# A change to a kernel

A Trainium2 kernel in raw Bass. Each change is traced through the code before it is run; then its result is given, and at the end why.

## The inputs

From the reference program:

~~~python
kernel_name = 'mk_gnn_preln_d4_gnn_r8_634df8'
~~~

The reference program's inputs, by name, type and shape:

~~~text
x: float32 [6250, 64]
src: int32 [200000]
dst: int32 [200000]
edge_attr_48: float32 [200000, 48]
edge_attr_64: float32 [200000, 64]
edge_type_16: int32 [200000]
L0_gnn_W_shared: float32 [64, 64]
L0_gnn_W_attn: float32 [1, 192]
L0_gnn_W_rel: float32 [16, 64, 64]
L2_gnn_W1: float32 [64, 128]
L2_gnn_b1: float32 [128]
L2_gnn_W2: float32 [128, 64]
L2_gnn_b2: float32 [64]
L2_gnn_W3: float32 [64, 128]
L2_gnn_b3: float32 [128]
L2_gnn_W4: float32 [128, 64]
L2_gnn_b4: float32 [64]
L3_gnn_u: float32 [64, 32]
L3_gnn_W1: float32 [144, 128]
L3_gnn_b1: float32 [128]
L3_gnn_W2: float32 [128, 128]
L3_gnn_b2: float32 [128]
L3_gnn_W3: float32 [128, 64]
L3_gnn_b3: float32 [64]
~~~

## The kernel

This version passes the check below. Parts that the changes do not touch are left out, as marked.

~~~python
import concourse.bass as bass
from concourse import mybir
from contextlib import ExitStack, contextmanager
N = 6250
E = 200000
D = 64
D48 = 48
R = 16
HID = 128
P = 128
BT = 4
NB = -(-N // (BT * P))
NT = NB * BT
NP = NT * P
NROW = NP + P
PAD_NODE = N + 50
K = 4
K3 = 2 * K
NC = -(-E // (P * K)) * K
ROUNDS = NC // K
# ... lines 21 to 28 left out
GN = 16
NG = -(-N // GN)
CG = 6
# ... lines 32 to 34 left out
NH = -(-NG // HG)
COUNT_MAX = 16.0
RING = 64
LO_RING = 32
LAG = 3
AHEAD = 13
TG = P // GN
# ... lines 42 to 64 left out
assert SB_REST * SB_K == E - NSB * SB and NSB == NG // TG and NSB % 3 == 0 and CAP < FRONT
assert PIECES == AHEAD_Z + 4 * (NG // TG) and FULL - PIECES * 8 == 2
assert 2 * HI - 1 == SRC_T and HI == A_SPLIT
assert NG == ROUNDS and NH % 2 == 1 and LO_RING == TG * K and K * AHEAD - RING == 5 * K - LO_RING
class Chain:
# ... lines 70 to 72 left out
    def also(self, ins):
        ins.then_inc(self.sem, 1)
        self.k += 1
    def link(self, ins):
        ins.then_inc(self.sem, 1)
        self.k += 1
        at = self.base + self.k
        self.eng.wait_ge(self.sem, at if self.i is None else self.i * self.per + at)
    @contextmanager
    def over(self, trips, per):
        self.base, self.k = self.base + self.k, 0
        with self.eng.Fori(0, trips) as i:
            self.i, self.per = i, per
            yield i
        assert self.k == per, (self.k, per)
        self.base, self.i, self.k = self.base + per * trips, None, 0
def build(nc, A, out):
    f32, f16, bf16, i32, i16, f8 = mybir.dt.float32, mybir.dt.float16, mybir.dt.bfloat16, mybir.dt.int32, mybir.dt.int16, mybir.dt.float8e4
    ALU, ACT, AX = mybir.AluOpType, mybir.ActivationFunctionType, mybir.AxisListType
    ctx = ExitStack()
    with ctx:
# ... lines 94 to 101 left out
        x_table = dram("x_table", [NP, D])
# ... lines 103 to 106 left out
        adjacency = dram("adjacency", [-(-NG // TG) * 2 * P * TG, HW])
# ... lines 108 to 111 left out
        ident16 = sb("ident16", [P, P], f16)
        before = sb("before", [P, P])
# ... lines 114 to 136 left out
        hid_T = sb("hid_T", [HID, NP])
# ... lines 138 to 141 left out
        early = [hid_T[:, q * NCT:(q + 1) * NCT] for q in range(4)]
# ... lines 143 to 151 left out
        key_tabs = [arena[:, q * (NCT // 2):(q + 1) * (NCT // 2)].bitcast(f16) for q in range(4)]
        key16 = {"src": key_tabs[0:2], "dst": key_tabs[2:4]}
        pair_key, minus_group, lo_key = key_tabs[0:3]
        at = 4 * (NCT // 2)
# ... lines 156 to 158 left out
        weights = [arena[:, at + q * CG * 2 * GN:at + (q + 1) * CG * 2 * GN].rearrange("p (c f) -> p c f", c=CG) for q in range(2)]
        at += 2 * CG * 2 * GN
        bucket_hot = [arena[:, at + q * BLK * NBK // 2:at + (q + 1) * BLK * NBK // 2].bitcast(f16).rearrange("p (k b) -> p k b", b=NBK) for q in range(2)]
        at += BLK * NBK
        bucket_sum2 = [arena[:, at + q * BLK // 2 * NBK // 2:at + (q + 1) * BLK // 2 * NBK // 2].bitcast(f16).rearrange("p (k b) -> p k b", b=NBK) for q in range(2)]
        at += BLK // 2 * NBK
        bucket_sum4 = [arena[:, at + q * BLK // 4 * NBK // 2:at + (q + 1) * BLK // 4 * NBK // 2].bitcast(f16).rearrange("p (k b) -> p k b", b=NBK) for q in range(2)]
        at += BLK // 4 * NBK
        lo_in = arena[:, at:at + TG * K]
        assert at + TG * K + 7 * WL // 2 <= 3 * ROWS_W
        arena_last = arena[:, 3 * ROWS_W - 7 * WL // 2:3 * ROWS_W]
        key_tabs_last = arena[:, 3 * (NCT // 2):4 * (NCT // 2)]
        at = 4 * (NCT // 2) + 4 * 8 * D
# ... lines 172 to 176 left out
        assert at + K * P <= 3 * ROWS_W
# ... lines 178 to 182 left out
        early_rows = [(block, k0, n, t[:, 0:n * WL // 2].bitcast(bf16).rearrange("p (k w) -> p k w", w=WL)) for block, k0, n, t in early_space]
# ... lines 184 to 197 left out
        comb3 = [ld_all[:, (K3 + k) * W3:(K3 + k + 1) * W3] for k in range(K3)]
        same3 = [ld_all[:, 2 * K3 * W3 + k * P:2 * K3 * W3 + (k + 1) * P] for k in range(K3)]
        l3_targets = sb("l3_targets", [P, K3], i32)
        work = sb("work", [P, 1824])
        hT2 = [work[:, q * 2 * P:(q + 1) * 2 * P] for q in range(2)]
        sum_rows = work[0:2 * GN, 0:TG * TW].rearrange("p (q w) -> p q w", w=TW)
        half_sums = [bank[6][0:2 * GN, 0:4 * TW], bank[7][0:2 * GN, 0:4 * TW]]
        rank_out, held_out = bank[2][:, 0:BLK * NBK], bank[2][:, BLK * NBK:(BLK + 1) * NBK]
        vT, xs = work[0:D, 512:1024], work[:, 1024:1536]
        stg = work[:, 1536:1792].rearrange("p (t d) -> p t d", d=D)
        XW = D + D48
        mlp_in = [arena[:, q * BT * XW:(q + 1) * BT * XW].rearrange("p (t d) -> p t d", d=XW) for q in range(2)]
        mlp_T, mlp_h1, mlp_h2 = (arena[:, 1024 + q * 512:1536 + q * 512] for q in range(3))
        assert 2 * BT * XW <= 1024
        width = lambda b: min(BT, SRC_T - b * BT)
        split_steps = 3 * (NSB - EARLY - 1)
        def step_piece(step):
            return step * (2 * NH * 6) // split_steps
        step_at = {step_piece(step): step for step in range(split_steps)}
        assert split_steps < 2 * NH * 6
        n_cols = (NSB + 1) * SB_K
        l3_pos = sb("l3_pos", [P, n_cols], i32)
        l3_key = sb("l3_key", [P, n_cols], f16)
        l3_bucket = work[:, 1024:1024 + n_cols // 2].bitcast(f16)
        assert 1024 + n_cols // 2 <= 1824
        l3_rank = sb("l3_rank", [P, SB_K])
        l3_held = sb("l3_held", [P, NBK], f16)
        l3_over = sb("l3_over", [P, NBK + 1])
        tri16, ones16 = sb("tri16", [P, P], f16), sb("ones16", [P, P], f16)
        io49 = sb("io49", [P, NBK], f16)
        ones = sb("ones", [P, P])
        twice = sb("twice", [P, D])
        count_key = sb("count_key", [P, HI * GN], i16)
        io256 = sb("io256", [P, 2 * P], f16)
        io16 = sb("io16", [P, GN])
        is_group = sb("is_group", [P, 4])
        minus_base = sb("minus_base", [P, NG])
        group_first, group_past = sb("group_first", [P, 4]), sb("group_past", [P, 4])
        first_chunk, last_chunk = sb("first_chunk", [P, 4]), sb("last_chunk", [P, 4])
        first_chunk_i = sb("first_chunk_i", [P, 4], i32)
        starts = sb("starts", [1, 4 * P], i32)
        verdict = sb("verdict", [P, 4])
        flags = sb("flags", [1, 2], i32)
        minus_max = sb("minus_max", [P, 1])
        over_sum = sb("over_sum", [P, 1])
        ring = ld_all[:, 0:RING * (TW + 1)].rearrange("p (c w) -> p c w", w=TW + 1)
        at = RING * (TW + 1)
        over = ld_all[:, at:at + 2 * NG]
        at += 2 * NG
        count_words = ld_all[:, at:at + 2 * HW]
        count_stage = count_words.bitcast(f8)
        at += 2 * HW
        over_junk = ld_all[:, at:at + GW // 2].bitcast(f16)
        at += GW // 2
        assert at + 14 * WL // 2 <= 2 * NT * D
        at = RING // 2 * (TW + 1)
        rel_stage = [ld_all[:, at + i * R * TW:at + (i + 1) * R * TW].rearrange("p (r d) -> p r d", r=R) for i in range(2)]
        assert 2 * R * TW <= at
        at, pair_hot, pair_in = 0, [], []
        for q in range(2):
            pair_hot.append(hid_T[:, at:at + CG * HI * GN // 2].bitcast(f16).rearrange("p (c f) -> p c f", c=CG))
# ... lines 259 to 266 stand in the diff
        a_half = [t.bitcast(f8).rearrange("p (g f) -> p g f", g=HG) for t in half_words]
        SORTED_W = CAPC * WL // 2
        sorted_in = [t.bitcast(bf16).rearrange("p (k w) -> p k w", w=WL)
                     for t in (ld_all[:, 0:SORTED_W], ld_all[:, SORTED_W:2 * SORTED_W], rel_and_z[:, 0:SORTED_W])]
        node_hot = [hid_T[:, q * CAPC * P // 2:(q + 1) * CAPC * P // 2].bitcast(bf16).rearrange("p (k f) -> p k f", f=P) for q in range(2)]
        node_keys = [sb(f"node_key{q}", [P, CAPC - DVE_HOTS]) for q in range(2)]
        top2 = work[:, 0:2 * D].rearrange("p (m d) -> p m d", d=D)
        scale_row, unscale, diag = work[:, 2 * D:3 * D], work[:, 3 * D:4 * D], work[:, 4 * D:4 * D + P]
        feature_top, feature_inv = sb("feature_top", [P, 1]), sb("feature_inv", [P, 1])
        S = {}
        SETUP = {"padded": 1, "h_ready": 2, "v_sd_ready": 3, "idx_cast": 4, "dst_ready": 7, "chunks_ready": 8, "verdict_ready": 9, "flag1_ready": 10}
        LATE = {"dense0": 1, "dense1": 2, "sums_wanted": 3}
        def s(name):
            if name not in S:
                S[name] = sem(name)
            return S[name]
        block = ctx.enter_context(nc.Block())
        col1 = lambda v: v.rearrange("(k a) -> k a", a=1)
        small = [(w_shared[:, 0:D], A["L0_gnn_W_shared"]), (w_shared[:, D:2 * D], A["L0_gnn_W_shared"]), (w_attn[:], A["L0_gnn_W_attn"].rearrange("a (k o) -> o (a k)", o=D)),
                 (w_rel[0:D, :, :], A["L0_gnn_W_rel"].rearrange("r i o -> i r o")),
                 (w_rel[D:2 * D, :, :], A["L0_gnn_W_rel"].rearrange("r i o -> i r o")),
                 (g_w1[:], A["L2_gnn_W1"]), (g_w2[:], A["L2_gnn_W2"]), (g_w3[:], A["L2_gnn_W3"]), (g_w4[:], A["L2_gnn_W4"]),
                 (g_b1[:], col1(A["L2_gnn_b1"])), (g_b3[:], col1(A["L2_gnn_b3"])),
                 (g_b2[:], A["L2_gnn_b2"].partition_broadcast(P)), (g_b4[:], A["L2_gnn_b4"].partition_broadcast(P)),
                 (m_w1[:], A["L3_gnn_W1"][0:D + D48, :]),
                 (m_w1u[:], A["L3_gnn_W1"][D + D48:D + D48 + 32, :]), (m_u[:], A["L3_gnn_u"][0:1, :].rearrange("a k -> k a")),
                 (m_w2[:], A["L3_gnn_W2"]), (m_w3[:], A["L3_gnn_W3"]),
                 (m_b1[:], col1(A["L3_gnn_b1"])), (m_b2[:], col1(A["L3_gnn_b2"])), (m_b3[:], A["L3_gnn_b3"].partition_broadcast(P))]
        def he_piece(c0, n):
            return A["edge_attr_64"][c0 * P:(c0 + n) * P, :].rearrange("(c p) d -> p c d", p=P)
        NODE_TAIL = N - (N // P) * P
        WHOLE = N // P
        def zero_table(eng, table, width, signal):
            flat = table.rearrange("(p a) d -> p (a d)", p=P)
            total, at, n = (NROW // P) * width, 0, 0
            while at < total:
                w = min(848, total - at)
                eng.dma_start(flat[:, at:at + w], zeros[:, 0:w]).then_inc(signal, 16)
                at, n = at + w, n + 1
            return n
        def node_rows(table):
            return table[0:NP, :].rearrange("(t p) d -> p t d", p=P)
        PASSES = [("l0", 2 * D + 1, "dst")] + [(f"agg{j}", D, "dst") for j in range(6)] + [("l3", D48 + 1, "src")]
        FAMILY = ["l0"] + ["agg"] * 6 + ["l3"]
        BEFORE = [0] + list(range(6)) + [0]
        DEPTH = [K] * 7 + [K3]
        COUNT = [NC] * 7 + [NC3]
        ROW_BANKS = [(0, 1)] * 7 + [(0, 1, 4, 5)]
        def sums(j):
            name = PASSES[j][0]
            return l0_sums if name == "l0" else l3_sums if name == "l3" else agg_sums[j % 2]
        def loads(j, k):
            per = {"l0": 3, "l3": 2, "agg": 1}[FAMILY[j]]
            return per * (BEFORE[j] * 2 + k // 2 + 1)
        @block.sync
        def _(sp):
            sp.wait_ge(s("setup"), SETUP["padded"])
            sp.dma_start(x[:, 0:WHOLE, :], A["x"][0:WHOLE * P, :].rearrange("(t p) d -> p t d", p=P)).then_inc(s("x_loaded"), 16)
            sp.dma_start(x[0:NODE_TAIL, WHOLE, :], A["x"][WHOLE * P:N, :]).then_inc(s("x_loaded"), 16)
            for n, name in enumerate(("src", "dst", "edge_type_16")):
                a, at = A[name], idx_stage[n]
# ... lines 328 to 335 left out
            def he_load(piece, q):
                sp.dma_start(he[q], A["edge_attr_64"][bass.ds(piece * (8 * P), 8 * P), :].rearrange("(c p) d -> p c d", p=P)).then_inc(s(f"he_loaded{q}"), 16)
            for n in range(4):
                he_load(n, n)
            def early_load(n):
                block, k0, cols, _ = early_rows[n]
                sp.dma_start(early_in[:, 0:cols * D48].rearrange("p (k d) -> p k d", d=D48),
                             A["edge_attr_48"][block * SB:(block + 1) * SB, :].rearrange("(p k) d -> p k d", k=SB_K)[:, k0:k0 + cols, :]).then_inc(s("x_loaded"), 16)
# ... lines 344 to 358 left out
            def zero_fill(at, w):
                sp.dma_start(flat_sorted[:, bass.ds(at, w)], zeros[:, 0:w // 2].bitcast(bf16)).then_inc(s("sorted_zeroed"), 16)
            def move_half(tile, half, n=4):
                sp.wait_ge(s("tile_copied"), tile * 2 + (half + 3))
                at = bass.ds(tile, 1)
# ... lines 364 to 382 left out
            for n in range((NG // TG) * 3, ZERO_DMAS):
# ... lines 384 to 387 left out
            LAST = NG // TG
            with sp.If(flag1):
# ... lines 390 to 407 left out
                move_half(LAST, 1, NG % TG - 4)
# ... lines 409 to 445 left out
            def l3_edges(r, k):
                sp.wait_ge(s("l3_comb_done"), r * K3 + (k + K))
                sp.dma_start(raw3_all[:, k:k + K, 0:D48], A["edge_attr_48"][bass.ds((r * K3 + k) * P, K * P), :].rearrange("(c p) d -> p c d", p=P)) \
# ... lines 449 to 471 left out
            for a in range(6):
# ... lines 473 to 480 left out
                with sp.If(flag2):
                    def half(at, side, used):
                        n = min(HG, NG - at * HG)
# ... lines 484 to 487 left out
                    coming = [(m, side, 2 * (NH * a + m) + side + 1) for m in range(0 if a == 0 else 1, NH) for side in range(2)]
                    if a < 5:
                        coming += [(0, side, 2 * NH * (a + 1) + side + 1) for side in range(2)]
                    for at, side, used in coming:
# ... lines 492 to 508 left out
            assert N - (NB - 1) * BT * P < P
# ... lines 510 to 529 left out
        def _(pool):
# ... lines 531 to 537 left out
            ch.link(pool.iota(discard_row[:], pattern=[[0, 1]], base=NP, channel_multiplier=1, allow_small_or_imprecise_dtypes=True))
            exact = dict(allow_small_or_imprecise_dtypes=True)
            ch.link(pool.memset(ones[:], 1.0))
            ch.link(pool.memset(minus_max[:], -COUNT_MAX))
            ch.link(pool.iota(count_key[:], pattern=[[1, HI * GN]], base=1, channel_multiplier=0, **exact))
            ch.link(pool.iota(io256[:], pattern=[[1, 2 * P]], base=1, channel_multiplier=0, **exact))
            ch.link(pool.iota(io16[:], pattern=[[1, GN]], base=0, channel_multiplier=0, **exact))
            ch.link(pool.iota(minus_base[:], pattern=[[-GN, NG]], base=0, channel_multiplier=0, **exact))
# ... lines 546 to 580 left out
            for n, (block, k0, cols, rows) in enumerate(early_rows):
# ... lines 582 to 590 left out
            for block, k0, cols, rows in early_rows:
                ins = pool.tensor_copy(rows[:, :, KEY:WL], l3_key[:, block * SB_K + k0:block * SB_K + k0 + cols].unsqueeze(2))
# ... lines 593 to 597 left out
            with pool.If(flag1):
                pool.wait_ge(s("ring_ready"), 1)
                for r in range(ROUNDS):
# ... lines 601 to 611 left out
                for block, k0, cols, rows in early_rows:
                    pool.wait_ge(s("l3_pos_ready"), block + 1)
                    pool.sem_inc(s("turn"), 1)
                    for k in range(cols):
                        at = block * SB_K + k0 + k
# ... lines 617 to 646 left out
        def _(act):
# ... lines 648 to 651 left out
            act.sem_inc(s("counts_read"), 1)
# ... lines 653 to 660 left out
            def edge_round(j, r, k0, count=None):
# ... lines 662 to 665 left out
                dma_free = r * 16 + b * ROUNDS * 16
                for k in range(K if name != "l3" else 0):
                    act.wait_ge(s(f"{fam}_gathered{k}"), dma_free)
                    act.copy(gather_idx[k][:], idx[:, bass.ds(k0 + k, 1)]).then_inc(s(f"{fam}_gather_idx"), 1)
                for k in range(n):
                    act.wait_ge(s(f"{fam}_scattered{k}"), dma_free)
                    if name != "l3":
                        act.copy(scatter_idx[k][:], dst_first[:, bass.ds(k0 + k, 1)])
                    act.wait_ge(s(f"{fam}_comb_done"), k0 + (k + 1 + b * NC + n))
# ... lines 675 to 680 left out
            def store_counts(b, q):
# ... lines 682 to 690 left out
                act.activation(over_junk[:, 0:w0], b0[:, 0:w0], ACT.Relu, bias=minus_max[:], accum_out=over[:, bass.ds(g * 2, 1)])
                act.activation(over_junk[:, w0:GW], b1[:, 0:GW - w0], ACT.Relu, bias=minus_max[:],
                               accum_out=over[:, bass.ds(g * 2 + 1, 1)]).then_inc(s("counts_read"), 1)
                act.wait_ge(s("counts_read"), g + 2)
                act.dma_start(adjacency_row[:, bass.ds(b, 1), q, :, :], count_words.rearrange("p (a o f) -> p a o f", a=1, o=2)).then_inc(s("counts_stored"), 16)
# ... lines 696 to 714 left out
            with act.If(flag1):
# ... lines 716 to 719 left out
                with act.Fori(0, NG // TG) as b:
# ... lines 721 to 724 left out
                for g in range(NG // TG * TG, NG):
                    if g % TG == 3:
                        tile_copy(NG // TG, g + 1, 0)
                    store_counts(g // TG, g % TG)
                tile_copy(NG // TG, NG, 1, NG % TG - 4)
                act.wait_ge(s("counts_stored"), NG * 16)
# ... lines 731 to 802 left out
            def dense(n, bias):
                m0 = n * NB
                def stage(b):
                    act.copy(stg[:], G[:, bass.ds(b * BT, BT), :]).then_inc(s("dense_staged"), 1)
# ... lines 807 to 840 left out
            with act.If(flag2):
                for t in range(NBK):
# ... lines 843 to 850 left out
                    for k in range(CAPC - DVE_HOTS):
                        ins = act.activation(hots[:, k, :], io256[:, 0:P], ACT.Abs, bias=node_keys[t % 2][:, k:k + 1], scale=-1.0)
# ... lines 853 to 868 left out
        def _(v):
# ... lines 870 to 872 left out
            fast = Chain(v, s("dve_fast_chain"))
# ... lines 874 to 958 left out
            link(v.tensor_scalar(last_chunk[:], last_chunk[:], CG - 0.5, None, ALU.is_gt))
            link(v.tensor_reduce(verdict[:, 2:3], last_chunk[:], axis=AX.X, op=ALU.add))
            link(v.scalar_tensor_tensor(last_chunk[:], group_first[:], -float(K) / GN, first_chunk[:], ALU.mult, ALU.add))
            link(v.tensor_scalar(first_chunk[:], last_chunk[:], K * (LAG + 1) - CG + 0.5, None, ALU.is_gt))
# ... lines 963 to 984 left out
            link(v.scalar_tensor_tensor(lo_key, src_f[:], 1.0, low_f, ALU.add, ALU.subtract))
# ... lines 986 to 998 left out
            def edge_round(j, i):
# ... lines 1000 to 1004 left out
                def same_rows(k):
                    v.wait_ge(s(f"{fam}_key_row"), c1[k])
                    v.wait_ge(s(f"{fam}_comb_done"), c1[k])
                    key = tab[:, bass.ds(i * n + k, 1)]
                    row = bank[banks[k % len(banks)]][:, 0:P]
                    ins = v.tensor_scalar(same3[k] if name == "l3" else same[k], row, key, None, ALU.is_equal)
                    if name == "l3":
                        v.wait_ge(s("l3_same_ready"), c1[k] + (len(banks) - 2))
                        ins = v.scalar_tensor_tensor(scratch[k % 2], row, key, before[:],
                                                     ALU.is_equal, ALU.mult, accum_out=dup3[:, k:k + 1])
                    ins.then_inc(s(f"{fam}_same_ready"), 1)
                def message(k):
                    v.wait_ge(s(f"l0_gathered{k}"), i * 16 + 16)
                    v.scalar_tensor_tensor(raw[k][:, TW + 1:2 * D + 2], raw[k][:, 0:1].to_broadcast([P, D]), z[:, bass.ds(i * K + k, 1)],
                                           raw[k][:, 1:TW], ALU.add, ALU.mult).then_inc(s("message_ready"), 1)
                def targets(k):
                    part = slice(k - K + 1, k + 1)
                    keys = src_f[:, bass.ds(i * n + (k - K + 1), K)]
# ... lines 1023 to 1049 left out
            def edge_pass(j):
                with v.Fori(0, ROUNDS) as i:
                    edge_round(j, i)
                sum_tables(j)
            def first_uses():
# ... lines 1055 to 1065 left out
                with v.Fori(0, ROUNDS) as i:
                    for k in range(K):
                        v.wait_ge(s("dup_row"), i * K + k + 1)
                        col = bass.ds(i * K + k, 1)
                        v.wait_ge(s("dup_done"), i * K + k + 3)
                        v.scalar_tensor_tensor(scratch[k % 2], bank[k][:, 0:P], dst_f[:, col], before[:],
                                               ALU.is_equal, ALU.mult, accum_out=dup_dst[:, col]).then_inc(s("dup_done"), 1)
# ... lines 1073 to 1078 left out
            def split_less(n, half):
                v.wait_ge(s("split_top"), 2 * n + half + 1)
                for top, cols in split_bank:
                    ins = v.tensor_tensor(ea_flat[n % 3][:, cols], ea_flat[n % 3][:, cols], top, ALU.subtract)
# ... lines 1083 to 1088 left out
                                     apply_absolute_value=True))
                link(v.tensor_copy(top2[:, 1, :], top2[:, 0, :]))
                v.sem_inc(s("split_ready"), 1)
                v.wait_ge(s("scale_mm"), 2 * a + 1)
                link(v.tensor_reduce(feature_top[:], bank[7][:, 0:P], axis=AX.X, op=ALU.max))
                power_of_two(feature_top[:])
                link(v.tensor_scalar(feature_top[:], feature_top[:], 2.0 ** -14, None, ALU.mult))
                link(v.tensor_scalar(unscale[:], twice[:], feature_top[:], None, ALU.mult))
                link(v.reciprocal(feature_inv[:], feature_top[:]))
                link(v.tensor_scalar(diag[:], ident[:], feature_inv[:], None, ALU.mult))
                v.sem_inc(s("split_ready"), 1)
                v.wait_ge(s("scale_mm"), 2 * a + 2)
                link(v.tensor_copy(scale_row[:], bank[7][:, 0:D]))
                scaled = G[:, 0:SRC_T, :]
                link(v.tensor_tensor(scaled, U[:, 0:SRC_T, :], scale_row[:].unsqueeze(1).to_broadcast([P, SRC_T, D]), ALU.mult))
                link(v.tensor_copy(x16[:, :, 0:D], scaled))
                link(v.tensor_tensor(x16[:, :, D:2 * D], scaled, x16[:, :, 0:D], ALU.subtract))
                link(v.memset(G[:, SRC_T:NT, :], 0))
                v.sem_inc(s("split_ready"), 1)
            def agg(a):
                with v.If(flag2):
                    chains.append(fast)
                    split_rows(a)
                    for i in range(2 * NH):
                        m, slot, n = 2 * NH * a + i, i // 2 % 2, min(HG, NG - i // 2 * HG) * GN
                        if i % 2:
                            v.wait_ge(s("half_mm"), m + 3)
                            v.wait_ge(s("half_fin"), m // 2 + 1)
                            if n % P:
                                v.memset(accT[slot][:, n:-(-n // P) * P], 0)
                            v.tensor_copy(accT[slot][:, 0:n], bank[slot][:, 0:n]).then_inc(s("acc_read"), 1)
                        blk, part = divmod(step_at.get(m, -1), 3)
                        if m in step_at and part < 2:
                            split_less(blk + 2, part)
                    v.wait_ge(s("half_out"), NH * (a + 1) + 2)
                    chains.pop()
                with v.Else():
                    chains.append(slow)
                    if a == 0:
                        with v.If(flag1):
                            chains.append(Chain(v, s("dve_unsorted_chain")))
                            first_uses()
                            chains.pop()
                        with v.Else():
                            v.sem_inc(s("turn"), 1)
                        link(v.memset(ld_all[:, 0:K3 * W3], 1.0))
                        v.sem_inc(s("raw3_ready"), 1)
                        with slow.over(ROUNDS3, 4) as r:
                            edge_round(7, r)
                        v.wait_ge(s("l3_idx_ready"), 2 * ROUNDS3)
                        for k in range(K3):
                            v.wait_ge(s(f"l3_scattered{k}"), 16 * ROUNDS3)
                    edge_pass(a + 1)
                    chains.pop()
            flag1 = v.value_load(flags[0:1, 0:1], min_val=0, max_val=1)
            with v.If(flag1):
                chains.append(fast)
                v.wait_ge(s("rel_h"), SRC_T + 1)
                for q in range(2):
                    v.wait_ge(s(f"rel_stored{q}"), 16 * len(range(q, SRC_T, 2)))
# ... lines 1149 to 1157 stand in the diff
                    return v.tensor_tensor(cols, cols, ring[:, bass.ds((r * K) & (RING - K), K), 0], ALU.add)
                def first_of(g):
                    return v.value_load(starts[0:1, bass.ds(g, 1)], min_val=0, max_val=NC)
                def pair_keys(g, q, first):
                    six = bass.ds(first, CG)
                    return v.scalar_tensor_tensor(pair_in[q % 2], minus_group[:, six], minus_base[:, bass.ds(g, 1)], pair_key[:, six],
                                                  ALU.is_equal, ALU.mult)
                def pair_hots(g, q):
                    v.wait_ge(s("summed"), g + (TG - 1))
                    for k in range(CG):
                        v.tensor_scalar(pair_hot[q % 2][:, k, :], count_key[:], pair_in[q % 2][:, k:k + 1], None, ALU.is_equal)
                def row_hots(g, q, first):
                    v.scalar_tensor_tensor(weights[q % 2][:, :, GN:2 * GN], dst_f[:, bass.ds(first, CG)].unsqueeze(2).to_broadcast([P, CG, GN]),
                                           minus_base[:, bass.ds(g, 1)], io16[:].unsqueeze(1).to_broadcast([P, CG, GN]), ALU.add, ALU.is_equal)
                def row_weights(q, first):
                    v.tensor_tensor(weights[q % 2][:, :, 0:GN], weights[q % 2][:, :, GN:2 * GN],
                                    z[:, bass.ds(first, CG)].unsqueeze(2).to_broadcast([P, CG, GN]), ALU.mult).then_inc(s("hot_ready"), 1)
                def bucket_hots(n, j):
                    cols = bass.ds(n * SB_K + j * BLK, BLK)
                    hot, two, four = bucket_hot[j % 2], bucket_sum2[j % 2], bucket_sum4[j % 2]
                    link(v.tensor_tensor(hot, l3_bucket[:, cols].unsqueeze(2).to_broadcast([P, BLK, NBK]),
                                         io49[:].unsqueeze(1).to_broadcast([P, BLK, NBK]), ALU.is_equal))
                    pairs = hot.rearrange("p (k two) b -> p k two b", two=2)
                    link(v.tensor_tensor(two, pairs[:, :, 0, :], pairs[:, :, 1, :], ALU.add))
                    pairs = two.rearrange("p (k two) b -> p k two b", two=2)
                    v.tensor_tensor(four, pairs[:, :, 0, :], pairs[:, :, 1, :], ALU.add).then_inc(s("bucket_hot"), 1)
                def ranks(n, j):
                    v.wait_ge(s("rank_mm"), n * 4 + (j + 1))
                    v.tensor_reduce(l3_rank[:, j * BLK:(j + 1) * BLK], rank_out.rearrange("p (k b) -> p k b", b=NBK),
                                    axis=AX.X, op=ALU.max).then_inc(s("rank_read"), 1)
                    v.tensor_copy(l3_held[:], held_out).then_inc(s("held_ready"), 1)
                def positions(n):
                    v.wait_ge(s("rank_read"), n * 4 + 5)
                    cols = bass.ds(n * SB_K, SB_K)
# ... lines 1192 to 1204 stand in the diff
                        pair_hots(g, q)
                        coming = first_of(g + 1) if q < TG - 1 else None
                        if q % 2:
# ... lines 1208 to 1219 stand in the diff
                            z_sum((m + 3) % 4, 8, z[:, bass.ds(b * 32 + (AHEAD_Z + m) * 8, 8)])
                        else:
                            if m:
                                ranks(b, m - 1)
                            bucket_hots(b, m)
# ... lines 1225 to 1231 stand in the diff
                v.wait_ge(s("he_free"), PIECES + 1)
# ... lines 1233 to 1246 stand in the diff
                            ranks(NSB, q // 2 - 1)
                        bucket_hots(NSB, q // 2)
                ranks(NSB, 3)
                positions(NSB)
                for half in range(2):
                    v.wait_ge(s(f"tile_moved{half}"), 16 * 3 * (4 * (NG // TG) + (4, NG % TG - 4)[half]) + 1)
                v.wait_ge(s("adjacency_ready"), 1)
                link(v.tensor_reduce(over_sum[:], over, axis=AX.X, op=ALU.add))
                v.wait_ge(s("overflow_mm"), 1)
                link(v.tensor_scalar(l3_over[:, 0:NBK], bank[2][:, 0:NBK], float(CAP), 0.0, ALU.subtract, ALU.max))
                link(v.tensor_reduce(l3_over[:, NBK:NBK + 1], l3_over[:, 0:NBK], axis=AX.X, op=ALU.add))
                link(v.tensor_tensor(over_sum[:], over_sum[:], l3_over[:, NBK:NBK + 1], ALU.add))
                v.sem_inc(s("over_ready"), 1)
                v.wait_ge(s("overflow_mm"), 2)
                link(v.tensor_scalar(flags[:, 1:2], bank[7][0:1, 0:1], 0.5, None, ALU.is_lt))
                chains.pop()
            with v.Else():
                v.wait_ge(s("const_ready"), EARLY_FROM + len(early_rows))
                chains.append(Chain(v, s("dve_unsorted_chain")))
                with chains[-1].over((PIECES - AHEAD_Z) // 4, 4) as i:
                    for m in range(4):
                        q = (m + 3) % 4
                        v.wait_ge(s(f"he_loaded{q}"), i * 16 + ((m + 3) // 4 * 16 + 16))
                        link(z_mult(q, 8))
                        z_sum(q, 8, z[:, bass.ds(i * 32 + (AHEAD_Z + m) * 8, 8)])
                v.wait_ge(s("he_loaded3"), 16 * (PIECES // 4) + 32)
                link(z_mult(3, 3))
                z_sum(3, 3, z[:, PIECES * 8:FULL + 1])
                v.wait_ge(s("he_free"), PIECES + 1)
                for k in range(K):
                    link(v.memset(raw[k], 1.0))
                first_uses()
                with v.Fori(0, ROUNDS) as i:
                    edge_round(0, i)
                sum_tables(0)
                link(v.memset(flags[:, 1:2], 0))
                chains.pop()
            v.sem_inc(s("flag2_ready"), 1)
            flag2 = v.value_load(flags[0:1, 1:2], min_val=0, max_val=1)
            with v.If(flag2):
                v.memset(rows16[0][:, :, ONE:KEY], 1.0)
                split_less(0, 0)
                split_less(0, 1)
            with v.Else():
                with v.If(flag1):
                    for block in range(EARLY):
                        v.wait_ge(s(f"l3_moved{block}"), 16 * SB_K)
                with v.Else():
                    v.sem_inc(s("turn"), 1)
            link(v.tensor_tensor(U[:], U[:], s12[:, :, 1:2].to_broadcast([P, NT, D]), ALU.mult))
            link(v.tensor_tensor(G[:], G[:], U[:], ALU.add))
            link(v.tensor_scalar(G[:], G[:], 0.0, None, ALU.max))
            link(v.tensor_tensor(x[:], x[:], G[:], ALU.add))
            with v.If(flag2):
                for block in range(EARLY):
                    v.wait_ge(s(f"l3_moved{block}"), 16 * SB_K)
                for rows in rows16[1:]:
                    v.memset(rows[:, :, ONE:KEY], 1.0)
                split_less(1, 0)
                split_less(1, 1)
# ... lines 1307 to 1327 left out
            def dense(n):
# ... lines 1329 to 1332 left out
                def hidden(b):
                    v.wait_ge(s("dense_relu"), b + (1 + m0))
                    blk = bass.ds(b * 512, 512)
                    if n == 0:
                        link(v.tensor_copy(hid_T[:, blk], xs[:]))
                        v.sem_inc(s("dense_x"), 1)
                    else:
                        v.tensor_tensor(xs[:], xs[:], hid_T[:, blk], ALU.add).then_inc(s("dense_x"), 1)
                def to_u(b):
                    v.wait_ge(s("dense_mm2"), b + (1 + m0))
                    v.tensor_tensor(U[:, bass.ds(b * BT, BT), :], bank[2][:, 0:BT * D].rearrange("p (t d) -> p t d", d=D),
                                    dinv[:, bass.ds(b * BT, BT)].unsqueeze(2).to_broadcast([P, BT, D]),
                                    ALU.mult).then_inc(s("dense_u"), 1)
                transposed(0)
                with ch.over(NB - 1, 1 - n) as b:
# ... lines 1348 to 1388 left out
            with v.If(flag2):
                chains.append(fast)
                def node_hots(t, slot, trip, q):
# ... lines 1392 to 1396 left out
                    v.tensor_tensor(node_hot[q][:, 0:DVE_HOTS, :], io256[:, 0:P].unsqueeze(1).to_broadcast([P, DVE_HOTS, P]),
                                    sorted_in[slot][:, 0:DVE_HOTS, KEY:WL].to_broadcast([P, DVE_HOTS, P]), ALU.is_equal).then_inc(s("node_hot"), 1)
# ... lines 1399 to 1421 left out
            with v.Else():
                chains.append(slow)
# ... lines 1424 to 1431 left out
        def _(pe):
# ... lines 1433 to 1472 left out
                for half in range(2):
                    if pair:
                        pe.wait_ge(s("rel_read"), 2 * pair - 1 + half)
                    for m in range(n):
                        rows = slice(m * D, m * D + D)
                        ins = pe.matmul(bank[1 + 2 * half + m][:], both[rows], w_rel[rows, half * 8:half * 8 + 8, :].rearrange("i r o -> i (r o)"),
                                        start=True, stop=True)
                    if half == 0:
                        ins.then_inc(s("rel_mm"), 1)
                if pair:
                    pe.wait_ge(s("rel_h"), t)
                pe.matmul(bank[5][:, 2 * t:2 * t + 2 * n], both, v_sd[:, 0:2 * n], start=True, stop=True).then_inc(s("rel_mm"), 1)
                if t % BT == 0 and t + BT < SRC_T:
                    node_T(b + 1)
                for _ in range(2):
                    if pair and index < 5 * len(groups):
                        index_work(index)
                        index += 1
            assert index == 5 * len(groups)
            pe.wait_ge(s("setup"), SETUP["verdict_ready"])
            pe.matmul(bank[6][:, 0:1], ones[:], verdict[:, 3:4], start=True, stop=True).then_inc(s("setup_mm"), 1)
            def key_row(dst_bank, name, col):
                hi, lo = key16[name]
                pe.matmul(dst_bank[:, 0:P], hi[:, col].to_broadcast([P, P]), ident16[:], start=True, stop=False)
                return pe.matmul(dst_bank[:, 0:P], lo[:, col].to_broadcast([P, P]), ident16[:], start=False, stop=True)
            def edge_round(j, i):
                name, width, key = PASSES[j]
                fam, b = FAMILY[j], BEFORE[j]
                src_buf = raw3 if name == "l3" else raw
                banks = ROW_BANKS[j]
                n = DEPTH[j]
                c1 = [i * n + k + 1 + b * NC for k in range(n)]
                def row(k):
                    pe.wait_ge(s(f"{fam}_same_ready"), c1[k])
                    key_row(bank[banks[k % len(banks)]], key, bass.ds(i * n + k, 1)).then_inc(s(f"{fam}_key_row"), 1)
                def combine(k):
                    pe.wait_ge(s(f"{fam}_same_ready"), c1[k] + len(banks))
                    if name == "l0":
                        pe.wait_ge(s("message_ready"), c1[k])
                    elif name == "l3":
                        if k % K == 0:
                            pe.wait_ge(s(f"edges_loaded{k // K}"), i * 16 + 16)
                    else:
                        pe.wait_ge(s(f"agg_gathered{k}"), i * 16 + 16 * (1 + b * ROUNDS))
                    pe.wait_ge(s(f"{fam}_comb_ready"), c1[k])
                    pe.matmul(bank[2 + k % 2][:, 0:width], same3[k] if name == "l3" else same[k], src_buf[k][:, 1:width + 1] if name == "l0" else src_buf[k][:, 0:width],
                              start=True, stop=True).then_inc(s(f"{fam}_comb_done"), 1)
                for k in range(len(banks)):
                    row(k)
                for k in range(n):
                    combine(k)
                    if k + len(banks) < n:
                        row(k + len(banks))
            def edge_pass(j):
                with pe.Fori(0, COUNT[j] // DEPTH[j]) as i:
                    edge_round(j, i)
            def sum_group(g, q, tile):
                first = pe.value_load(starts[0:1, bass.ds(g, 1)], min_val=0, max_val=NC)
                pe.wait_ge(s("hot_ready"), g + 1)
                pe.wait_ge(s("counts_read"), g)
# ... lines 1533 to 1539 stand in the diff
                    pe.wait_ge(s("tile_copied"), tile * 2 + (q // 4 + 1))
                for k in range(CG):
                    ins = pe.matmul(half_sums[q // 4][:, q % 4 * TW:(q % 4 + 1) * TW], weights[q % 2][:, k, :],
                                    ring[:, bass.ds((first + k) & (RING - 1), 1), 1:TW + 1].rearrange("p a w -> p (a w)"),
                                    start=k == 0, stop=k == CG - 1)
                ins.then_inc(s("summed"), 1)
            def dup_rows():
                pe.wait_ge(s("dst_first_ready"), 1)
                with pe.Fori(0, ROUNDS) as i:
                    for k in range(K):
                        pe.wait_ge(s("dup_done"), i * K + k + 1)
                        key_row(bank[k], "dst", bass.ds(i * K + k, 1)).then_inc(s("dup_row"), 1)
                pe.wait_ge(s("dst_first_ready"), 2)
            pe.wait_ge(s("setup"), SETUP["flag1_ready"])
            flag1 = pe.value_load(flags[0:1, 0:1], min_val=0, max_val=1)
            with pe.If(flag1):
                pe.wait_ge(s("starts_moved"), 32)
                pe.wait_ge(s("rel_h"), SRC_T + 1)
                def rank_block(blk, j):
                    hot, at = bucket_hot[j % 2], rank_out
                    pe.wait_ge(s("bucket_hot"), blk + 1)
                    pe.wait_ge(s("rank_read"), blk + 1)
                    pe.wait_ge(s("held_ready"), blk + 1)
                    pe.matmul(at, tri16[:], hot.rearrange("p k b -> p (k b)"), start=True, stop=False)
                    two, four = bucket_sum2[j % 2], bucket_sum4[j % 2]
                    pe.matmul(at.rearrange("p (k two b) -> p k two b", two=2, b=NBK)[:, :, 1, :], ones16[:],
                              hot.rearrange("p (k two) b -> p k two b", two=2)[:, :, 0, :], start=False, stop=False)
                    for k in range(0, BLK // 2, 2):
                        pe.matmul(at[:, (2 * k + 2) * NBK:(2 * k + 4) * NBK].rearrange("p (k b) -> p k b", b=NBK), ones16[:],
                                  two[:, k:k + 1, :].to_broadcast([P, 2, NBK]), start=False, stop=False)
                    pe.matmul(at[:, BLK // 2 * NBK:BLK * NBK].rearrange("p (k b) -> p k b", b=NBK), ones16[:],
                              four[:, 0:1, :].to_broadcast([P, BLK // 2, NBK]), start=False, stop=False)
                    pe.matmul(at.rearrange("p (k b) -> p k b", b=NBK), ones16[:],
                              l3_held[:].unsqueeze(1).to_broadcast([P, BLK, NBK]), start=False, stop=True)
                    pe.matmul(held_out, ident16[:], l3_held[:], start=True, stop=False)
                    for k in range(BLK // 4):
                        ins = pe.matmul(held_out, ident16[:], four[:, k, :], start=False, stop=k == BLK // 4 - 1)
                    ins.then_inc(s("rank_mm"), 1)
                with pe.Fori(0, NG // TG) as b:
                    for q in range(TG):
                        sum_group(b * TG + q, q, b)
                        if q % 2 == 0:
                            rank_block(b * 4 + q // 2, q // 2)
                for g in range(NG // TG * TG, NG):
                    sum_group(g, g % TG, NG // TG)
                    if g % 2 == 0:
                        rank_block(g // 2, g % TG // 2)
                pe.wait_ge(s("held_ready"), NSB * 4 + 5)
                pe.wait_ge(s("rank_read"), NSB * 4 + 5)
                pe.matmul(bank[2][:, 0:NBK], ones16[:], l3_held[:], start=True, stop=True).then_inc(s("overflow_mm"), 1)
                pe.wait_ge(s("over_ready"), 1)
                pe.matmul(bank[7][:, 0:1], ones[:], over_sum[:], start=True, stop=True).then_inc(s("overflow_mm"), 1)
            with pe.Else():
                dup_rows()
                edge_pass(0)
            pe.wait_ge(s("flag2_ready"), 1)
            flag2 = pe.value_load(flags[0:1, 1:2], min_val=0, max_val=1)
            def agg(a):
                with pe.If(flag2):
                    pe.wait_ge(s("split_ready"), 3 * a + 1)
                    pe.transpose(bank[7][:, 0:P], top2[:].rearrange("p m d -> p (m d)"), ident[:]).then_inc(s("scale_mm"), 1)
# ... lines 1601 to 1620 left out
                    m0, rest = NH * a, NG - (NH - 1) * HG
# ... lines 1622 to 1643 left out
            def dense(n, wa, wb):
# ... lines 1645 to 1651 left out
                def first(b):
# ... lines 1653 to 1661 left out
                with pe.Fori(0, NB - 1) as b:
                    first(b)
                    transpose(b + 1)
                    second(b)
                first(NB - 1)
# ... lines 1667 to 1745 left out
~~~

## The check

Each version is built for the chip and then run in the instruction-level simulator with its race detector on. The run must end, and the outputs must be finite and agree with the reference within bounds. A version can fail by a data race, a semaphore race, a deadlock, NaN or inf, wrong values, a read of memory that it has not written, or a refusal by the build. The simulator fills memory that was never written with NaN and refuses most reads of bytes that still belong to an earlier tile.

## Change 1, to the kernel above

~~~diff
--- before.py
+++ after.py
@@ -259,8 +259,13 @@
             at += CG * HI * GN // 2
             pair_in.append(hid_T[:, at:at + CG])
             at += CG
-        lo_ring = hid_T[:, at:at + LO_RING * P].bitcast(f16).rearrange("p (c f) -> p c f", c=LO_RING)
-        assert at + LO_RING * P <= NP
+        low_hot, low_in = [], []
+        for q in range(2):
+            low_hot.append(hid_T[:, at:at + CG * P].bitcast(f16).rearrange("p (c f) -> p c f", c=CG))
+            at += CG * P
+            low_in.append(hid_T[:, at:at + CG])
+            at += CG
+        assert at <= NP
         count_bank = [(4, 5), (0, 1)]
         x16 = ld_all[:, 0:SRC_T * P // 2].bitcast(f16).rearrange("p (t f) -> p t f", t=SRC_T)
         half_words = [t[:, 0:HG * HW] for t in (ld_all[:, NT * D:2 * NT * D], rel_and_z[:, :])]
@@ -1149,9 +1154,11 @@
                 v.memset(ring[:, RING // 2:RING, :], 1.0).then_inc(s("ring_ready"), 1)
                 for t in (G[:, SRC_T - 1:NT, :], U[:, SRC_T - 1:NT, :], cnt[:, SRC_T - 1:NT]):
                     link(v.memset(t, 0))
-                def low_hots(r, q, k0):
-                    for k in range(K):
-                        v.tensor_scalar(lo_ring[:, q * K + k, :], io256[:], lo_in[:, k0 + k:k0 + k + 1], None, ALU.is_equal)
+                def low_keys(q, first):
+                    return v.tensor_copy(low_in[q % 2], lo_key[:, bass.ds(first, CG)])
+                def low_hots(q):
+                    for k in range(CG):
+                        v.tensor_scalar(low_hot[q % 2][:, k, :], io256[:], low_in[q % 2][:, k:k + 1], None, ALU.is_equal)
                 def add_source_term(r, half, parity):
                     v.wait_ge(s(f"ring_in{parity}"), half * (16 * K) + 16 * K)
                     cols = z[:, bass.ds(r * K, K)]
@@ -1192,13 +1199,11 @@
                     v.scalar_tensor_tensor(l3_pos[:, cols], l3_bucket[:, cols], float(CAP), l3_rank[:], ALU.mult, ALU.add) \
                         .then_inc(s("l3_pos_ready"), 1)
                 link(v.memset(count_words[:, GW // 4:2 * HW], 0))
-                link(v.tensor_copy(lo_in[:, 0:LAG * K], lo_key[:, 0:LAG * K]))
                 for r in range(LAG):
-                    low_hots(r, r, r * K)
                     link(add_source_term(r, r // 2, r % 2))
-                with fast.over(NG // TG, 2 + 4 + 2 * TG - 1 + 8) as b:
+                with fast.over(NG // TG, 2 + 4 + 3 * TG - 2 + 8) as b:
                     first = first_of(b * TG)
-                    fast.also(v.tensor_copy(lo_in, lo_key[:, bass.ds(b * (TG * K) + LAG * K, TG * K)]))
+                    fast.also(low_keys(0, first))
                     link(pair_keys(b * TG, 0, first))
                     for q in range(TG):
                         m, r, g = q // 2, q + LAG, b * TG + q
@@ -1208,12 +1213,13 @@
                             v.wait_ge(s(f"he_loaded{(m + 3) % 4}"), b * 16 + ((m + 3) // 4 * 16 + 16))
                             fast.also(z_mult((m + 3) % 4, 8))
                         row_hots(g, q, first)
-                        low_hots(r, r % TG, q * K)
+                        low_hots(q)
                         v.wait_ge(s("he_free"), b * 4 + (m + 3))
                         if coming is None:
                             link(add_source_term(b * TG + r, b * (TG // 2) + r // 2, r % 2))
                         else:
                             fast.also(add_source_term(b * TG + r, b * (TG // 2) + r // 2, r % 2))
+                            fast.also(low_keys(q + 1, coming))
                             link(pair_keys(g + 1, q + 1, coming))
                         row_weights(q, first)
                         if q % 2:
@@ -1225,7 +1231,6 @@
                         first = coming
                     ranks(b, 3)
                     positions(b)
-                link(v.tensor_copy(lo_in[:, 0:K * (ROUNDS % TG)], lo_key[:, ROUNDS // TG * TG * K + LAG * K:ROUNDS // TG * TG * K + LAG * K + K * (ROUNDS % TG)]))
                 v.wait_ge(s("he_loaded3"), 16 * (PIECES // 4) + 32)
                 link(z_mult(3, 3))
                 z_sum(3, 3, z[:, PIECES * 8:FULL + 1])
@@ -1233,14 +1238,15 @@
                 for g in range(NG // TG * TG, NG):
                     q, r = g % TG, g + LAG
                     first = first_of(g)
+                    fast.also(low_keys(q, first))
                     link(pair_keys(g, q, first))
                     pair_hots(g, q)
                     row_hots(g, q, first)
+                    low_hots(q)
                     if r < ROUNDS:
-                        low_hots(r, r % TG, q * K)
                         link(add_source_term(r, r // 2, r % 2))
                     else:
-                        link(v.memset(lo_in[:, 0:1], 0))
+                        link(v.memset(minus_max[:], -COUNT_MAX))
                     row_weights(q, first)
                     if q % 2 == 0:
                         if q:
@@ -1533,7 +1539,7 @@
                 b0, b1 = (bank[n] for n in count_bank[q % 2])
                 w0 = HI * GN
                 for k in range(CG):
-                    low = lo_ring[:, bass.ds((first + k) & (LO_RING - 1), 1), :].rearrange("p a f -> p (a f)")
+                    low = low_hot[q % 2][:, k, :]
                     pe.matmul(b0[:, 0:w0], low[:, 0:P], pair_hot[q % 2][:, k, 0:w0], start=k == 0, stop=k == CG - 1)
                     pe.matmul(b1[:, 0:GW - w0], low[:, P:2 * P], pair_hot[q % 2][:, k, 0:GW - w0], start=k == 0, stop=k == CG - 1)
                 if q % 4 == 0:
~~~

### Trace

1. The hunks in order.
- Hunk 1: `lo_ring` in `hid_T` gives way to two `low_hot` buffers and two `low_in` buffers.
- Hunk 2: `low_keys` is added, and `low_hots(q)` now covers CG = 6 chunks.
- Hunk 3: the `lo_in` copies and prologue hots go, the loop's chain count becomes `2 + 4 + 3 * TG - 2 + 8`, and `low_keys(0, first)` is added.
- Hunk 4: the loop body calls `low_hots(q)` and `low_keys(q + 1, coming)`.
- Hunk 5: the tail's `lo_in` copy goes.
- Hunk 6: the tail gets `low_keys`, an unconditional `low_hots(q)`, and a memset of `minus_max` in place of one of `lo_in`.
- Hunk 7: PE reads `low_hot[q % 2][:, k, :]`.

2. Sizes. N = 6250, so NB = 13, NT = 52, NP = 6656. SRC_T is not printed; 49 node tiles would give HI = 25. Each pair buffer is then 6*25*16/2 = 1200 words plus 6, so `at` = 2412. Each low buffer is 6*128 = 768 words, which is 6*256 f16, plus 6, so `at` ends at 3960. The old ring ended at 2412 + 4096 = 6508. The new extent lies inside the old one, and the assert holds.

3. Operands. `low_in` is fp32 copied from the f16 `lo_key`, then used as a [P,1] scalar; the Trainium skill allows a pointer scalar of any 1-, 2- or 4-byte dtype. `low[:, 0:P]` and `low[:, P:2 * P]` are f16 slices of [P,256]. Values: the old ring slot `(first + k) & 31` held the one-hot of `lo_key` for chunk first+k. The new buffer holds that same chunk directly, and `bass.ds(first, CG)` is the range `pair_keys` already reads.

4. Chain count. Does 36 match? One trip has low_keys 1 + 7 = 8, pair_keys 1 + 7 = 8, add_source_term 8, z_mult 4, and bucket_hots 4*2 = 8. The sum is 36, and 2+4+24-2+8 = 36. The old body gave 1+8+8+4+8 = 29, equal to the old constant. The assertion in `over` holds.

5. Is `low_in` complete before its scalar reads? At q = 0, `fast.also(low_keys(0, first))` is followed by `link(pair_keys(...))`, whose wait counts both increments. For q = 1..7 the `also` is likewise followed by a link, one iteration ahead of `low_hots`. The tail has the same pair of lines. For reuse, `low_keys(q + 1)` overwrites the buffer read by `low_hots(q - 1)`, earlier on the same engine with linked waits between. The Trainium skill gives VectorE a strict FIFO queue. That question closes.

6. Can DVE overwrite `low_hot[q % 2]` while PE reads it? `pair_hots(g, q)` waits `summed` >= g + 7 before `low_hots(q)`. The initial increments of `summed` are left out, but a two-slot buffer needs group g-2 finished, and the same wait guards `pair_hot`, whose slots alternate identically. An initial count of 8 makes g = 2 wait for 9, which is group 0 finished. The increment sits on the last sum matmul, after the count matmuls, and matmuls complete in program order. In the other direction, PE waits `hot_ready` >= g + 1, incremented by `row_weights` after `low_hots`. Both directions close.

7. Tail. ROUNDS = NG = 391, NG // TG = 48, so the tail runs g = 384..390 with LAG = 3. `r < ROUNDS` holds for g = 384..387. At g = 388, 389, 390 the else branch issues `link(v.memset(minus_max[:], -COUNT_MAX))`.

8. Who else uses `minus_max`? Pool writes it at setup. ACT reads it in `store_counts`: two `act.activation(..., bias=minus_max[:], ...)` for every group, the last group included. So a VectorE write now meets ScalarE reads. The value written equals the value held, so the result does not change. The question is whether something orders the accesses.

9. Order at g = 388. Before its memset, DVE passes `summed` >= 395, meaning `sum_group(386)` has finished under the count of step 6. That PE group waited `counts_read` >= 386. `counts_read` starts with one increment and gains one per `store_counts`, so 386 says groups through 384 have been stored. `store_counts(385)` and `store_counts(386)` may still be reading the bias, and group 387 also if PE has gone on, since its `hot_ready` increment was issued before the memset.

10. Does another wait on DVE cover it? Between the tail's start and this memset the printed calls are `first_of`, `low_keys`, `pair_keys`, `pair_hots`, `row_hots`, `low_hots`, `add_source_term` (waits on `ring_in`), `row_weights`, `ranks` and `bucket_hots`. `ranks(NSB, 0)` at g = 386 waits on `rank_mm` from the block after `sum_group(384)`, which is weaker. The chain links order DVE only with itself. No printed wait carries a recent ACT completion.

11. Later direction: `store_counts(388)` consumes counts whose matmuls wait `hot_ready` 389, incremented after the linked memset, so that read is ordered. The unordered pair is the memset at 388 against the bias reads of 385, 386 and 387. Those at 389 and 390 repeat the pattern against 386 to 389. The old line wrote `lo_in[:, 0:1]`, which the printed code gives no reader on another engine.

12. Remaining places. `lo_in` keeps its definition but no writer or printed reader. Removing the prologue hots drops no wait. PE's inline `first` is still needed for `ring`.

13. Weighing. The ring replacement, its chain count and its buffer guards hold. The fault is the rewrite of `minus_max` by VectorE while ScalarE may be using it as bias, with nothing that orders the two. It is met whenever the `flag1` branch runs, which is the branch that the change edits; the lines that form that flag are only partly printed. The same constant is stored, so wrong values are not expected, and the race detector should report it.

Verdict before the run: it fails with a data race (chance of passing: 12 in 100).

### Result

The version failed with a data race.

~~~text
RaceCondition: Single-core race (core 0)
WRITE(minus_max) without proper synchronization with prior op READ(minus_max) which is Activation instruction #2213, but this WRITE is only synchronized with Activation instructions through #2203.
Prior Instruction I-13443 : ACT Activation out=[dt.float16@ld_all_set+10812:[[13312, 128], [1, 384]], dt.float32@ld_all_set+4997:[[6656, 128], [1, 1]]] in=[dt.float32@bank5_set:[[512, 128], [1, 384]], dt.float32@minus_max_set:[[1, 128], [1, 1]], 1, 0] func=ActivationFunctionType.Relu  update:S[counts_read]++1
Current Instruction I-17327 : DVE Memset out=[dt.float32@minus_max_set:[[1, 128], [1, 1]]] mode=Const constant=3246391296  update:S[dve_fast_chain]++1
~~~

## Trying a fix

Step 9 found this: the DVE Memset I-17327 writes `minus_max` while ACT's Relu I-13443, the `bank5` bias read in `store_counts`, is #2213 and DVE is synchronized only through #2203. The repair tried here takes a DVE-only target; the link itself stays, since it orders `row_hots` before `row_weights`.

~~~diff
--- before.py
+++ after.py
@@ -1247,5 +1247,5 @@
                         link(add_source_term(r, r // 2, r % 2))
                     else:
-                        link(v.memset(minus_max[:], -COUNT_MAX))
+                        link(v.memset(lo_in[:, 0:1], 0))
                     row_weights(q, first)
                     if q % 2 == 0:
~~~

`lo_in` is still defined, and no printed line on another engine touches it, so `minus_max` keeps only its setup write. One link replaces one link, so the chain count stays. The six-chunk hots and their guards are untouched. The remaining risk is a fault hidden by the first one, such as a left-out reuse of `lo_key` or of the `lo_in` columns in `arena`; the old kernel made this same write, so that risk is small. Chance of passing: 92 in 100.

The patched version passed the check.

The run confirms that the memset of `minus_max` was the whole fault that the check saw, and that the ring replacement passes with it gone; the patched version was not run on a chip. The patch cures the fault: VectorE no longer writes the bias. It gives up only that line of the change, and the filler write goes back to `lo_in`. The run does not test whether the link is needed.

## Why change 1 failed

The rule is the message's: a write must be synchronized with prior reads of the same buffer by another engine, whatever value it stores.

Before the change two things protected these lines. The filler memset went to `lo_in[:, 0:1]`, which no printed line gives to another engine, and `minus_max` was written only in Pool's setup among the printed lines.

Chip, not run: the constant is -16.0, the value already held, so changed results are unlikely. The Trainium skill's architecture page calls unsynchronized concurrent access to the same memory a real hazard.

The trace in hindsight. Steps 8 to 10 decided it: they name the shared bias and find no wait on VectorE that carries the last ScalarE stores.

The recount agrees with steps 2 and 4: `low_in` ends at 3960 words, the chain gives 8 + 8 + 8 + 4 + 8 = 36, and the old one 29. The message's 384 columns match GW - 400 with HI = 25 if GW, whose line is left out, is 784.

Steps 6 and 9 rest on the initial value of `summed`, and step 2 on SRC_T; those lines are left out. The patched version keeps the ring replacement and passes, which settles in the simulator the questions of steps 4 to 6. The trace named no second fault, and the run showed none.

To carry over. When a filler write on one engine is moved to another buffer, list every engine that reads that buffer, constants used as a bias included, and find the wait that carries the last reader's completion to the writer, even if the same value is rewritten.
